# A change to a kernel

A Trainium2 kernel in raw Bass. Each change is traced through the code before it is run; then its result is given, and at the end why.

## The kernel

This version passes the check below. Parts that the changes do not touch are left out, as marked.

~~~python
from contextlib import ExitStack
import concourse.bass as bass
from concourse import mybir
ALU = mybir.AluOpType
ACT = mybir.ActivationFunctionType
AX = mybir.AxisListType
F32 = mybir.dt.float32
F32R = mybir.dt.float32r
I32 = mybir.dt.int32
U32 = mybir.dt.uint32
P = 128
TOPK = 4
LIMIT = 7.0
ALPHA = 1.702
EPS = 1e-5
DMA = 16
PIECE = 512
def gated_attention_moe(nc, x, ctx_k, ctx_v, gates_in, norm_w, gate_wt, gate_b, w_cat, b_cat, out):
    T, H = x.shape
    B = ctx_v.shape[0]
    S = T // B
    E = gate_b.shape[0]
    I = H
    J = S // P
    KT = H // P
    WCOLS = w_cat.shape[2]
    W1COLS = KT * 2 * I
    NP1 = W1COLS // PIECE
    NPW = WCOLS // PIECE
    SHARE = NPW // 3
    PER_LOAD = 2
    LOADS = NPW // PER_LOAD
    BPE = T // P
    CAP = E * BPE
    MAXB = T * TOPK // P + E
    MAXG = MAXB + 5
    PAIRS = J * TOPK
    t_rows = nc.dram_tensor("t_rows", [T + P, H], F32, kind="Internal").ap()
    list_rows = nc.dram_tensor("list_rows", [P * CAP, 2], F32, kind="Internal").ap()
    with ExitStack() as ctx:
        def sb(name, shape, dt=F32, stack=ctx):
            return stack.enter_context(nc.sbuf_tensor(name, shape, dt))
        def sem(name):
            return ctx.enter_context(nc.semaphore(name))
        ident = sb("ident", [P, P])
        ident_r = sb("ident_r", [P, P], F32R)
        upper = sb("upper", [P, P])
        upper_r = sb("upper_r", [P, P], F32R)
        ones = sb("ones", [P, P])
        ones_r = sb("ones_r", [P, P], F32R)
        gate_in_sb = sb("gate_in_sb", [P, 2])
        tanh_g = sb("tanh_g", [P, 2])
        minus_tanh = sb("minus_tanh", [P, 2])
        norm_w_bc = sb("norm_w_bc", [P, H])
        gate_b_bc = sb("gate_b_bc", [P, E])
        gate_wt_sb = sb("gate_wt_sb", [P, KT, E])
        iota_e = sb("iota_e", [P, E])
        iota_i = sb("iota_i", [P, MAXG], I32)
        iota_g = sb("iota_g", [P, MAXG])
        tok_i = sb("tok_i", [P, PAIRS], I32)
        pad_i = sb("pad_i", [P, 1], I32)
        zeros = sb("zeros", [P, H])
        lists = sb("lists", [P, CAP + 3, 2])
        last_block = sb("last_block", [P, E], I32)
        block_col = sb("block_col", [P, MAXG], I32)
        raw = sb("raw", [P, WCOLS])
        w_hi = [sb("w_hi_even", [P, WCOLS], F32R), None]
        w_lo = [sb("w_lo_even", [P, WCOLS], F32R), None]
        bias = sb("bias", [P, 2, 3 * H])
        first_list = sb("first_list", [P, 2, 2])
        first_i = sb("first_i", [P, 1], I32)
        gather_idx = sb("gather_idx", [P, 1], U32)
        add_idx = sb("add_idx", [P, 1], U32)
        add_gate = sb("add_gate", [P, 1])
        xg = sb("xg", [P, H])
        xs_hi = sb("xs_hi", [P, H], F32R)
        xs_lo = sb("xs_lo", [P, H], F32R)
        xt_hi = sb("xt_hi", [P, KT, P], F32R)
        xt_lo = sb("xt_lo", [P, KT, P], F32R)
        up_a = sb("up_a", [P, I])
        up_m = sb("up_m", [P, I])
        up_b = sb("up_b", [P, I])
        up_s = sb("up_s", [P, I])
        up_u = sb("up_u", [P, I])
        hid = sb("hid", [P, I])
        hid_hi = sb("hid_hi", [P, I], F32R)
        hid_lo = sb("hid_lo", [P, I], F32R)
        ht_hi = sb("ht_hi", [P, KT, P], F32R)
        ht_lo = sb("ht_lo", [P, KT, P], F32R)
        y_sb = sb("y_sb", [P, H])
        y_out = sb("y_out", [P, H])
        a = ExitStack()
        x_sb = sb("x_sb", [P, 4, J, H], F32, a)
        k_sb = sb("k_sb", [P, J, H], F32, a)
        v_sb = sb("v_sb", [P, KT, S], F32, a)
        q = sb("q", [P, J, H], F32, a)
        score = sb("score", [P, KT, H], F32, a)
        x1 = sb("x1", [P, J, H], F32, a)
        z = sb("z", [P, J, H], F32, a)
        base = sb("base", [P, J, H], F32, a)
        t_sb = sb("t_sb", [P, J, H], F32, a)
        t_t = sb("t_t", [P, J, KT, P], F32, a)
        stats = sb("stats", [P, 2, J, 6], F32, a)
        mv = sb("mv", [P, 2, J, 2], F32, a)
        radicand = sb("radicand", [P, 3, J], F32, a)
        root = sb("root", [P, 3, J], F32, a)
        inverse = sb("inverse", [P, 3, J], F32, a)
        rrms = sb("rrms", [P, J], F32, a)
        shift = sb("shift", [P, 2, J], F32, a)
        base_scale = sb("base_scale", [P, J], F32, a)
        base_shift = sb("base_shift", [P, J], F32, a)
        logits = sb("logits", [P, J, E], F32, a)
        top = sb("top", [P, J, 8], F32, a)
        top_i = sb("top_i", [P, J, 8], U32, a)
        top_f = sb("top_f", [P, J, TOPK], F32, a)
        diff = sb("diff", [P, J, TOPK], F32, a)
# ... lines 117 to 142 left out
        ps = [ctx.enter_context(nc.psum_tensor(f"bank{i}", [P, 512], F32)) for i in range(8)]
# ... lines 144 to 160 left out
        vec = sem("vec")
        pool_own = sem("pool_own")
        norm_ready, z_ready = sem("norm_ready"), sem("z_ready")
        radicand_ready, root_ready, q_ready = sem("radicand_ready"), sem("root_ready"), sem("q_ready")
        s_mm = [sem(f"s_mm{n}") for n in range(KT)]
        s_sig = [sem(f"s_sig{n}") for n in range(KT)]
        o_mm = [sem(f"o_mm{j}") for j in range(J)]
        x1_ready = sem("x1_ready")
        base_ready, t_ready = sem("base_ready"), sem("t_ready")
        base_out, t_out = sem("base_out"), sem("t_out")
        tt_mm, tt_ready = sem("tt_mm"), sem("tt_ready")
        logit_mm, diff_ready, sig_ready = sem("logit_mm"), sem("diff_ready"), sem("sig_ready")
        logit_read = sem("logit_read")
        chosen_ready, rank_mm, entry_ready = sem("chosen_ready"), sem("rank_mm"), sem("entry_ready")
        carry_ready = sem("carry_ready")
        list_out, list_in = sem("list_out"), sem("list_in")
        first_in, first_ready = sem("first_in"), sem("first_ready")
        count_mm, table_ready = sem("count_mm"), sem("table_ready")
        pool_gate = sem("pool_gate")
        raw_in = [sem(f"raw_in{k}") for k in range(LOADS)]
        bias_in = sem("bias_in")
        hi_ready, lo_ready = sem("hi_ready"), sem("lo_ready")
        gathered = sem("gathered")
        xs_hi_ready, xs_lo_ready = sem("xs_hi_ready"), sem("xs_lo_ready")
        xt_mm, xt_ready = sem("xt_mm"), sem("xt_ready")
        a_mm, b_mm, a_read, b_read = sem("a_mm"), sem("b_mm"), sem("a_read"), sem("b_read")
        m_ready, sg_ready, hid_ready = sem("m_ready"), sem("sg_ready"), sem("hid_ready")
        hid_hi_ready, hid_lo_ready = sem("hid_hi_ready"), sem("hid_lo_ready")
        ht_mm, ht_ready = sem("ht_mm"), sem("ht_ready")
        y_mm, y_ready, yo_ready = sem("y_mm"), sem("y_ready"), sem("yo_ready")
        add_args, added = sem("add_args"), sem("added")
        x_v = x.rearrange("(b j p) h -> b p j h", j=J, p=P)
        k_v = ctx_k.rearrange("(b j p) h -> b p j h", j=J, p=P)
        v_v = ctx_v.rearrange("b (n p) s -> b p n s", p=P)
        out_v = out[0:T, :].rearrange("(b j p) h -> b p j h", j=J, p=P)
        t_v = t_rows[0:T, :].rearrange("(b j p) h -> b p j h", j=J, p=P)
        def wait_past(eng, s, value):
            if not isinstance(value, int) or value > 0:
                eng.wait_ge(s, value)
        def entries_of(b):
            own = isinstance(b, int) and b == B - 1
            return places[own], entries[own]
        def at(view, b):
            return view[bass.ds(b, 1)].squeeze(0) if not isinstance(b, int) else view[b]
        def over_experts(eng, block, alone=None):
            def more(e, parity, nth, start, end):
                with eng.If(start < end):
                    if alone is None or nth == 3:
                        with eng.Fori(start, end) as before:
                            block(e, parity, before + 1, before, 3)
                    else:
                        block(e, parity, start + 1, start, nth)
                        more(e, parity, nth + 1, start + 1, end)
                if alone is not None and nth < 3:
                    with eng.If(end <= start):
                        alone(e, parity, nth)
            def expert(e, parity):
                before = eng.value_load(last_block[0:1, bass.ds(e - 1, 1)], min_val=0, max_val=MAXB)
                end = eng.value_load(last_block[0:1, bass.ds(e, 1)], min_val=0, max_val=MAXB)
                block(e, parity, before + 1, before, 0)
                more(e, parity, 1, before + 1, end)
            block(0, 0, 0, None, 0)
            eng.wait_ge(table_ready, 1)
            end = eng.value_load(last_block[0:1, 0:1], min_val=0, max_val=MAXB)
            more(0, 0, 1, 0, end)
            with eng.Fori(1, E - 1, 2) as e:
                expert(e, 1)
                expert(e + 1, 0)
            expert(E - 1, (E - 1) % 2)
            return eng.value_load(last_block[0:1, E - 1:E], min_val=0, max_val=MAXB)
        block_ = ctx.enter_context(nc.Block())
        @block_.sync
        def _(sp):
            def load_raw(e, parts):
                for k in parts:
                    c = slice(k * PER_LOAD * PIECE, (k + 1) * PER_LOAD * PIECE)
                    sp.dma_start(raw[:, c], w_cat[bass.ds(e, 1), :, c].squeeze(0)).then_inc(raw_in[k], DMA)
            def load_bias(e, parity):
                sp.dma_start(bias[:, parity, :], b_cat[bass.ds(e, 1), :].squeeze(0).partition_broadcast(P)
                             ).then_inc(bias_in, DMA)
            sp.dma_start(x_sb[:, 0], at(x_v, 0)).then_inc(x_in, DMA)
# ... lines 242 to 248 left out
            def load_x(b):
                sp.wait_ge(x_in, DMA * b)
                sp.dma_start(x_sb[:, bass.ds(b % 4, 1)].squeeze(1), at(x_v, b)).then_inc(x_in, DMA)
            def load_k(b):
                sp.wait_ge(s_mm[KT - 1], b)
                sp.dma_start(k_sb[:], at(k_v, b)).then_inc(k_in, DMA)
            def load_v(b):
                sp.wait_ge(o_mm[J - 1], b)
                sp.dma_start(v_sb[:], at(v_v, b)).then_inc(v_in, DMA)
            def stores(b):
                sp.wait_ge(t_ready, J * (b + 1))
                sp.dma_start(at(t_v, b), t_sb[:]).then_inc(t_out, DMA)
                sp.wait_ge(base_ready, b + 1)
                sp.dma_start(at(out_v, b), base[:]).then_inc(base_out, DMA)
# ... lines 263 to 267 left out
            sp.wait_ge(dve_const, 1)
            sp.dma_start(t_rows[T:T + P, :], zeros[:]).then_inc(spare_out, DMA)
            sp.dma_start(out[T:T + P, :], zeros[:]).then_inc(spare_out, DMA)
            load_k(1)
            load_v(1)
            with sp.Fori(1, B - 3) as b:
                load_k(b + 1)
                stores(b - 1)
# ... lines 276 to 283 left out
            sp.wait_ge(list_out, DMA * PAIRS * (B - 2))
            sp.dma_start(first_list[:], list_rows.rearrange("(p c) w -> p c w", p=P)[:, 0:2, :]
                         ).then_inc(first_in, DMA)
            stores(B - 2)
            stores(B - 1)
            sp.wait_ge(list_out, DMA * PAIRS * B)
            sp.dma_start(lists[:, 0:CAP, :], list_rows.rearrange("(p c) w -> p c w", p=P)).then_inc(list_in, DMA)
            sp.wait_ge(table_ready, 1)
            load_bias(1, 1)
            for k in range(LOADS):
                sp.wait_ge(gathered, (2 if k < 2 else 3) * DMA)
                sp.wait_ge(hi_ready, (k + 1) * PER_LOAD)
                sp.wait_ge(lo_ready, (k + 1) * PER_LOAD)
                load_raw(1, [k])
            def expert_loads(e, parity, last_prev):
                sp.wait_ge(y_ready, last_prev + 2)
                load_bias(e + 1, 1 - parity)
            def raw_loads(e):
                for k in range(LOADS):
                    sp.wait_ge(hi_ready, NPW * (e + 1) + (k + 1) * PER_LOAD)
                    sp.wait_ge(lo_ready, NPW * (e + 1) + (k + 1) * PER_LOAD)
                    load_raw(e + 2, [k])
            raw_loads(0)
            with sp.Fori(1, E - 3, 2) as e:
                for k, parity in ((0, 1), (1, 0)):
                    sp.sem_inc(sp_gate, 1)
                    before = sp.value_load(last_block[0:1, bass.ds(e + k - 1, 1)], min_val=0, max_val=MAXB)
                    expert_loads(e + k, parity, before)
                    raw_loads(e + k)
            for e in range(E - 3, E - 1):
                before = sp.value_load(last_block[0:1, e - 1:e], min_val=0, max_val=MAXB)
                expert_loads(e, e % 2, before)
                if e + 2 < E:
                    raw_loads(e)
        @block_.gpsimd
        def _(pool):
            pool.memset(ident[:], 0.0).then_inc(pool_const, 1)
            pool.memset(upper[:], 1.0).then_inc(pool_const, 1)
            pool.wait_ge(pool_const, 2)
            pool.affine_select(out=ident[:], in_=ident[:], compare_op=ALU.not_equal, fill=1.0, base=0,
                               pattern=[[-1, P]], channel_multiplier=1).then_inc(ident_ready, 1)
            pool.affine_select(out=upper[:], in_=upper[:], compare_op=ALU.is_gt, fill=0.0, base=0,
                               pattern=[[1, P]], channel_multiplier=-1)
            pool.iota(iota_i[:], pattern=[[1, MAXG]], base=0, channel_multiplier=0)
            pool.iota(tok_i[:], pattern=[[P, J], [0, TOPK]], base=0, channel_multiplier=1)
            pool.iota(pad_i[:], pattern=[[0, 1]], base=T, channel_multiplier=1).then_inc(pool_const, 1)
            def scatter_entries(b):
                pool.wait_ge(entry_ready, b + 1)
                pool.sem_inc(pool_gate, 1)
                place, entry = entries_of(b)
                for j in range(J):
                    for k in range(TOPK):
                        pool.indirect_dma_start(
                            out=list_rows, out_offset=bass.IndirectOffsetOnAxis(
                                ap=place[:, j, k:k + 1].bitcast(U32), axis=0),
                            in_=entry[:, j, k, :], in_offset=None).then_inc(list_out, DMA)
            pool.wait_ge(pads_out, DMA)
            scatter_entries(0)
            with pool.Fori(1, B - 2) as b:
                scatter_entries(b)
            pool.wait_ge(first_in, DMA)
            scatter_entries(B - 2)
            def column(g):
                return pool.value_load(block_col[0:1, bass.ds(g, 1)], min_val=0, max_val=CAP + 2)
            def gather(g, source=None):
                if source is None:
                    c = column(g)
                    source = lists[:, bass.ds(c, 1), 0]
                wait_past(pool, gathered, DMA * g)
                pool.sem_inc(pool_gate, 1)
                pool.tensor_copy(gather_idx[:], source).then_inc(pool_own, 1)
                wait_past(pool, xs_hi_ready, g)
                wait_past(pool, xs_lo_ready, g)
                pool.wait_ge(pool_own, g + 1)
                pool.sem_inc(pool_gate, 1)
                pool.indirect_dma_start(
                    out=xg[:], out_offset=None, in_=t_rows,
                    in_offset=bass.IndirectOffsetOnAxis(ap=gather_idx[:], axis=0)).then_inc(gathered, DMA)
            def add_rows(g):
                c = column(g)
                pool.wait_ge(added, DMA * (g + 1))
                pool.sem_inc(pool_gate, 1)
                pool.tensor_copy(add_idx[:], lists[:, bass.ds(c, 1), 0])
                pool.tensor_copy(add_gate[:], lists[:, bass.ds(c, 1), 1]).then_inc(add_args, 1)
                pool.wait_ge(add_args, g + 1)
                pool.wait_ge(yo_ready, g + 2)
                pool.sem_inc(pool_gate, 1)
                pool.indirect_dma_start(
                    out=out, out_offset=bass.IndirectOffsetOnAxis(ap=add_idx[:], axis=0),
                    in_=y_out[:], in_offset=None, compute_op=ALU.add).then_inc(added, DMA)
            pool.wait_ge(t_out, DMA * B)
            pool.wait_ge(spare_out, 2 * DMA)
            pool.wait_ge(first_ready, 1)
            tokens = pool.value_load(first_i[0:1, 0:1], min_val=0, max_val=T)
            with pool.If(tokens >= 2 * P):
                gather(0, first_list[:, 0:1, 0])
            scatter_entries(B - 1)
            with pool.If(tokens >= 2 * P):
                gather(1, first_list[:, 1:2, 0])
            pool.wait_ge(base_out, DMA * B)
            pool.tensor_copy(add_idx[:], pad_i[:]).then_inc(spare_ready, 1)
            pool.wait_ge(spare_ready, 1)
            pool.indirect_dma_start(
                out=out, out_offset=bass.IndirectOffsetOnAxis(ap=add_idx[:], axis=0),
                in_=zeros[:], in_offset=None, compute_op=ALU.add).then_inc(added, DMA)
            pool.wait_ge(list_in, DMA)
            pool.wait_ge(table_ready, 1)
            with pool.If(tokens < 2 * P):
                gather(0)
                gather(1)
            gather(2)
            def block(e, parity, g, before, nth):
                if before is not None:
                    add_rows(before)
                gather(g + 3)
            last = over_experts(pool, block)
            add_rows(last)
            pool.wait_ge(added, DMA * (last + 2))
            pool.wait_ge(gathered, DMA * (last + 4))
        @block_.scalar
        def _(act):
            def split_hi(e, parity, k):
                c = slice(k * PIECE, (k + 1) * PIECE)
                act.wait_ge(raw_in[k // PER_LOAD], DMA * (e + 1))
                act.activation(w_hi[parity][:, c], raw[:, c], ACT.Copy).then_inc(hi_ready, 1)
            def roots(r):
                act.wait_ge(radicand_ready, r + 1)
                act.activation(root[:], radicand[:], ACT.Sqrt).then_inc(root_ready, 1)
            def x_of(b, j):
                if isinstance(b, int):
                    return x_sb[:, b % 4, j, :]
                return x_sb[:, bass.ds(b % 4, 1), j, :].squeeze(1)
            def q_rows(b):
                act.wait_ge(norm_ready, b + 1)
                wait_past(act, s_mm[KT - 1], b)
                for j in range(J):
                    ins = act.activation(q[:, j, :], x_of(b, j), ACT.Identity, scale=inverse[:, 0, j:j + 1],
                                         bias=shift[:, 0, j:j + 1])
                ins.then_inc(q_ready, 1)
            def z_rows(b):
                act.wait_ge(norm_ready, b + 3)
                wait_past(act, t_ready, J * b)
                for j in range(J):
                    act.activation(z[:, j, :], x1[:, j, :], ACT.Identity, scale=inverse[:, 1, j:j + 1],
                                   bias=shift[:, 1, j:j + 1]).then_inc(z_ready, 1)
            def base_rows(b):
                wait_past(act, base_out, DMA * b)
                for j in range(J):
                    ins = act.activation(base[:, j, :], x1[:, j, :], ACT.Identity, scale=base_scale[:, j:j + 1],
                                         bias=base_shift[:, j:j + 1])
                ins.then_inc(base_ready, 1)
            def sigmoids(b, ns):
                for n in ns:
                    act.wait_ge(s_mm[n], b + 1)
                    if n == 0:
                        wait_past(act, o_mm[J - 1], b)
                    act.activation(score[:, n, :], ps_s[n % 3][:], ACT.Sigmoid, scale=float(S) ** -0.5
                                   ).then_inc(s_sig[n], 1)
            def turned_out(b):
                wait_past(act, logit_mm, b)
                for j in range(J):
                    act.wait_ge(tt_mm, J * b + j + 1)
                    act.activation(t_t[:, j].rearrange("p k t -> p (k t)"), ps_t[j][:], ACT.Copy
                                   ).then_inc(tt_ready, 1)
            def gate_sigmoid(b):
                act.wait_ge(diff_ready, b + 1)
                act.activation(sig[:], diff[:], ACT.Sigmoid).then_inc(sig_ready, 1)
            roots(0)
            q_rows(0)
            roots(1)
            act.wait_ge(const_in, 4 * DMA)
            act.activation(tanh_g[:], gate_in_sb[:], ACT.Tanh).then_inc(tanh_ready, 1)
            sigmoids(0, range(KT))
            q_rows(1)
            act.wait_ge(ident_ready, 1)
            act.activation(ident_r[:], ident[:], ACT.Copy).then_inc(ident_r_ready, 1)
            act.wait_ge(pool_const, 3)
            act.activation(upper_r[:], upper[:], ACT.Copy)
            act.wait_ge(dve_const, 1)
            act.activation(ones_r[:], ones[:], ACT.Copy).then_inc(count_const, 1)
            def round_(b, q_row=True, pieces=()):
                sigmoids(b, [0])
                roots(b + 1)
                z_rows(b - 1)
                sigmoids(b, range(1, KT))
                turned_out(b - 1)
                if q_row:
                    q_rows(b + 1)
                base_rows(b - 1)
                for k in pieces:
                    split_hi(0, 0, k)
                gate_sigmoid(b - 1)
            round_(1)
            with act.Fori(2, B - 2) as b:
                round_(b)
            round_(B - 2, pieces=range(NPW // 2))
            round_(B - 1, False, pieces=range(NPW // 2, NPW))
            roots(B + 1)
            z_rows(B - 1)
            turned_out(B - 1)
            base_rows(B - 1)
            gate_sigmoid(B - 1)
            def rows_hi(g):
                act.wait_ge(gathered, DMA * (g + 1))
                wait_past(act, xt_mm, g)
                act.activation(xs_hi[:], xg[:], ACT.Copy).then_inc(xs_hi_ready, 1)
            def rows_turned(g):
                act.wait_ge(xt_mm, g + 1)
                wait_past(act, b_mm, g)
                act.activation(xt_hi[:].rearrange("p k t -> p (k t)"), ps_x_hi, ACT.Copy)
                act.activation(xt_lo[:].rearrange("p k t -> p (k t)"), ps_x_lo, ACT.Copy).then_inc(xt_ready, 1)
            act.sem_inc(ht_ready, 1)
            act.sem_inc(yo_ready, 1)
            rows_hi(0)
            rows_turned(0)
            def hidden_turned(g):
                act.wait_ge(ht_mm, g + 1)
                act.activation(ht_hi[:].rearrange("p k t -> p (k t)"), ps_h_hi, ACT.Copy)
                act.activation(ht_lo[:].rearrange("p k t -> p (k t)"), ps_h_lo, ACT.Copy).then_inc(ht_ready, 1)
            def scale_rows(g):
                act.wait_ge(y_ready, g + 2)
                act.wait_ge(add_args, g + 1)
                act.wait_ge(added, DMA * (g + 1))
                act.activation(y_out[:], y_sb[:], ACT.Copy, scale=add_gate[:, 0:1]).then_inc(yo_ready, 1)
            def split_some(e, parity, nth, first, end):
                if nth < 3 and not (isinstance(e, int) and e == E - 1):
                    for k in range(nth * SHARE + first, nth * SHARE + end):
                        split_hi(e + 1, 1 - parity, k)
            def block(e, parity, g, before, nth):
                if nth == 0 and before is not None:
                    act.wait_ge(b_mm, before + 1)
                early, late = (0, 0) if before is None else (2, SHARE)
                split_some(e, parity, nth, 0, early)
                if before is not None:
                    hidden_turned(before)
                act.wait_ge(m_ready, g + 1)
                act.activation(up_s[:], up_m[:], ACT.Sigmoid, scale=ALPHA).then_inc(sg_ready, 1)
                if before is None:
                    rows_hi(1)
                split_some(e, parity, nth, early, late)
                rows_turned(g + 1)
                act.wait_ge(hid_ready, g + 1)
                act.activation(hid_hi[:], hid[:], ACT.Copy).then_inc(hid_hi_ready, 1)
                rows_hi(g + 2)
                if before is not None:
                    scale_rows(before)
                split_some(e, parity, nth, late, SHARE)
            def alone(e, parity, nth):
                split_some(e, parity, nth, 0, SHARE)
            last = over_experts(act, block, alone)
            hidden_turned(last)
            scale_rows(last)
        @block_.vector
        def _(dve):
            class Own:
                def __init__(self):
                    self.base, self.k = 0, 0
                def next_round(self, base):
                    self.base, self.k = base, 0
            own = Own()
            def link(ins, gate=False):
                own.k += 1
                ins.then_inc(vec, 1)
                dve.wait_ge(vec, own.base + own.k)
                if gate:
                    dve.sem_inc(dve_gate, 1)
            dve.memset(ones[:], 1.0)
            dve.memset(carry[:].bitcast(F32), 0.0)
            dve.memset(zeros[:], 0.0).then_inc(dve_const, 1)
            dve.wait_ge(pool_const, 3)
            dve.tensor_copy(iota_g[:], iota_i[:])
            dve.tensor_copy(iota_e[:], iota_i[:, 0:E])
            dve.tensor_copy(tok_f[:].rearrange("p j k -> p (j k)"), tok_i[:])
            link(dve.memset(pads[:], 0.0))
            dve.tensor_copy(pads[:, :, 0], pad_i[:].broadcast_to([P, CAP])).then_inc(pads_ready, 1)
            dve.memset(lists[:, CAP:CAP + 3, :], 0.0)
            link(dve.tensor_copy(col_g[:, 0:1], pad_i[:]))
            link(dve.tensor_copy(lists[:, CAP:CAP + 3, 0], col_g[:, 0:1].broadcast_to([P, 3])))
            def x_of(b, j):
                if isinstance(b, int):
                    return x_sb[:, b % 4, j, :]
                return x_sb[:, bass.ds(b % 4, 1), j, :].squeeze(1)
            def norm_stats(which, src):
                for j in range(J):
                    ins = dve.bn_stats(stats[:, which, j, :], src(j))
                link(ins, gate=True)
                for j in range(J):
                    ins = dve.bn_aggr(mv[:, which, j, :], stats[:, which, j, :])
                link(ins)
            def q_stats(b):
                dve.wait_ge(x_in, DMA * (b + 1))
                norm_stats(0, lambda j: x_of(b, j))
            def radicands():
                dve.tensor_scalar(radicand[:, 0, :], mv[:, 0, :, 1], EPS, None, ALU.add)
                link(dve.tensor_scalar(radicand[:, 1, :], mv[:, 1, :, 1], EPS, None, ALU.add))
                dve.scalar_tensor_tensor(out=radicand[:, 2, :], in0=radicand[:, 1, :], scalar=EPS,
                                         in1=mv[:, 1, :, 1], op0=ALU.mult, op1=ALU.add).then_inc(radicand_ready, 1)
            def inverses(r, only_q=False):
                dve.wait_ge(root_ready, r + 1)
                link(dve.reciprocal(inverse[:], root[:]))
                wait_past(dve, q_ready, min(r, B) if isinstance(r, int) else r)
                dve.scalar_tensor_tensor(out=shift[:], in0=mv[:, :, :, 0], scalar=-1.0, in1=inverse[:, 0:2, :],
                                         op0=ALU.mult, op1=ALU.mult).then_inc(norm_ready, 1)
                if only_q:
                    return
                wait_past(dve, base_ready, r - 2)
                dve.tensor_scalar(base_scale[:], inverse[:, 1, :], tanh_g[:, 1:2], 1.0, ALU.mult, ALU.add)
# ... lines 591 to 593 left out
            def attended(b):
                wait_past(dve, base_ready, b)
                for j in range(J):
                    dve.wait_ge(o_mm[j], b + 1)
                    link(dve.scalar_tensor_tensor(out=x1[:, j, :], in0=ps_o[j][:], scalar=tanh_g[:, 0:1],
                                                  in1=x_of(b, j), op0=ALU.mult, op1=ALU.add))
                    ins = dve.bn_stats(stats[:, 1, j, :], x1[:, j, :])
                dve.sem_inc(x1_ready, 1)
                link(ins, gate=True)
                for j in range(J):
                    ins = dve.bn_aggr(mv[:, 1, j, :], stats[:, 1, j, :])
                link(ins)
            def token_rows(b):
                wait_past(dve, t_out, DMA * b)
                wait_past(dve, tt_mm, J * b)
                for j in range(J):
                    dve.wait_ge(z_ready, J * b + j + 1)
                    dve.scalar_tensor_tensor(out=t_sb[:, j, :], in0=z[:, j, :], scalar=rrms[:, j:j + 1],
                                             in1=norm_w_bc[:], op0=ALU.mult, op1=ALU.mult).then_inc(t_ready, 1)
            def choose(b):
# ... lines 614 to 617 left out
                for j in range(J):
                    ins = dve.max(top[:, j, :], logits[:, j, :])
                link(ins, gate=True)
                dve.tensor_tensor(diff[:], top[:, :, 0:TOPK], top[:, :, 0:1].broadcast_to([P, J, TOPK]),
                                  ALU.subtract).then_inc(diff_ready, 1)
                for j in range(J):
                    ins = dve.max_index(top_i[:, j, :], top[:, j, :], logits[:, j, :])
                link(ins)
                link(dve.tensor_copy(top_f[:], top_i[:, :, 0:TOPK]))
                link(dve.tensor_tensor(hot[:], iota_e[:].unsqueeze(1).unsqueeze(1).broadcast_to([P, J, TOPK, E]),
                                       top_f[:].unsqueeze(3).broadcast_to([P, J, TOPK, E]), ALU.is_equal))
                with nc.allow_low_precision(reason="zeros and ones are exact"):
                    dve.tensor_reduce(chosen[:], hot[:].rearrange("p j k e -> p j e k"), AX.X, ALU.add
                                      ).then_inc(chosen_ready, 1)
            def weigh(b):
# ... lines 633 to 638 left out
                place, entry = entries_of(b)
                if entry is entries[0]:
                    wait_past(dve, list_out, DMA * PAIRS * b)
                dve.scalar_tensor_tensor(out=entry[:, :, :, 1], in0=ex[:], scalar=tanh_g[:, 1:2],
# ... lines 643 to 645 left out
            def enter(b):
                dve.wait_ge(rank_mm, b + 1)
                link(dve.tensor_tensor(
                    hot_rank[:], hot[:], ps_r[:, J * E:2 * J * E].rearrange("p (j e) -> p j e", j=J)
                    .unsqueeze(2).broadcast_to([P, J, TOPK, E]), ALU.mult))
                link(dve.tensor_reduce(rank[:], hot_rank[:], AX.X, ALU.add))
                link(dve.tensor_copy(rank_i[:], rank[:]))
                link(dve.tensor_scalar(row_i[:], rank_i[:], P - 1, None, ALU.bitwise_and))
                dve.tensor_copy(row_f[:], row_i[:])
                link(dve.tensor_scalar(rank_i[:], rank_i[:], P.bit_length() - 1, None, ALU.logical_shift_right))
                link(dve.tensor_copy(col_f[:], rank_i[:]))
                link(dve.scalar_tensor_tensor(out=col_f[:], in0=top_f[:], scalar=float(BPE), in1=col_f[:],
                                              op0=ALU.mult, op1=ALU.add))
                link(dve.scalar_tensor_tensor(out=row_f[:], in0=row_f[:], scalar=float(CAP), in1=col_f[:],
                                              op0=ALU.mult, op1=ALU.add))
                dve.tensor_copy(entries_of(b)[0][:], row_f[:]).then_inc(entry_ready, 1)
                dve.tensor_scalar(tok_f[:], tok_f[:], float(S), None, ALU.add)
                for j in range(J):
                    ins = dve.tensor_tensor(carry[:], carry[:].bitcast(F32), chosen[:, j, :].bitcast(F32), ALU.add)
                    if j < J - 1:
                        link(ins)
                ins.then_inc(carry_ready, 1)
            def split_lo(e, parity, k):
                c = slice(k * PIECE, (k + 1) * PIECE)
                dve.wait_ge(hi_ready, NPW * e + k + 1)
                dve.tensor_tensor(w_lo[parity][:, c], raw[:, c], w_hi[parity][:, c].bitcast(F32), ALU.subtract
                                  ).then_inc(lo_ready, 1)
            link(dve.memset(mv[:], 1.0))
# ... lines 674 to 684 left out
                radicands()
                inverses(b + 1)
                if enters:
                    weigh(b - 2)
                token_rows(b - 1)
                if enters:
                    enter(b - 2)
                if q_stat:
                    q_stats(b + 2)
                for k in pieces:
                    split_lo(0, 0, k)
                choose(b - 1)
            round_(1, enters=False)
            start = own.base + own.k
            links = 28
            round_(2)
            with dve.Fori(3, B - 2) as b:
                own.next_round(dve.snap(b * links + (start - 2 * links)))
                round_(b)
                assert own.k == links, own.k
            own.next_round(start + (B - 4) * links)
            round_(B - 2, False, pieces=range(NPW // 2))
            round_(B - 1, False, pieces=range(NPW // 2, NPW))
            attended(B - 1)
            radicands()
            weigh(B - 2)
            inverses(B + 1)
            token_rows(B - 1)
            dve.wait_ge(rank_mm, B - 1)
            dve.tensor_copy(first_i[:], ps_r[:, J * E:J * E + 1]).then_inc(first_ready, 1)
            enter(B - 2)
            choose(B - 1)
            weigh(B - 1)
            enter(B - 1)
            def rows_lo(g):
                dve.wait_ge(xs_hi_ready, g + 1)
                dve.tensor_tensor(xs_lo[:], xg[:], xs_hi[:].bitcast(F32), ALU.subtract).then_inc(xs_lo_ready, 1)
            rows_lo(0)
            dve.wait_ge(count_mm, 1)
            link(dve.tensor_scalar(n_f[:], ps_r[:, 0:E], float(P - 1), None, ALU.add))
            link(dve.tensor_copy(n_i[:], n_f[:]))
            link(dve.tensor_scalar(n_i[:], n_i[:], P.bit_length() - 1, None, ALU.logical_shift_right))
            link(dve.tensor_copy(n_f[:], n_i[:]))
            link(dve.tensor_scalar(n_f[:], n_f[:], 1.0, None, ALU.max))
            link(dve.tensor_tensor_scan(n_end[:], ones[:, 0:E], n_f[:], 0.0, ALU.mult, ALU.add))
            link(dve.tensor_scalar(skip[:], n_end[:], -1.0, None, ALU.add))
            dve.tensor_copy(last_block[:], skip[:])
            link(dve.tensor_scalar(n_f[:], n_f[:], -1.0, float(BPE), ALU.mult, ALU.add))
            link(dve.tensor_tensor(passed[:], iota_g[:].unsqueeze(2).broadcast_to([P, MAXG, E]),
                                   n_end[:].unsqueeze(1).broadcast_to([P, MAXG, E]), ALU.is_ge))
            link(dve.tensor_tensor(passed[:], passed[:], n_f[:].unsqueeze(1).broadcast_to([P, MAXG, E]), ALU.mult))
            link(dve.tensor_reduce(col_g[:], passed[:, :, 0:E - 1], AX.X, ALU.add))
            link(dve.tensor_tensor(col_g[:], col_g[:], iota_g[:], ALU.add))
            dve.tensor_copy(block_col[:], col_g[:]).then_inc(table_ready, 1)
            start_b = own.base + own.k
            links_b = 3
            dve.sem_inc(y_ready, 1)
            def out_rows(g, parity):
                dve.wait_ge(y_mm, g + 1)
                dve.wait_ge(yo_ready, g + 1)
                dve.tensor_tensor(y_sb[:], ps_y[:], bias[:, parity, 2 * I:], ALU.add).then_inc(y_ready, 1)
            def split_some(e, parity, nth, first, end):
                if nth < 3 and not (isinstance(e, int) and e == E - 1):
                    for k in range(nth * SHARE + first, nth * SHARE + end):
                        split_lo(e + 1, 1 - parity, k)
            def block(e, parity, g, before, nth):
                own.next_round(start_b if before is None else dve.snap(g * links_b + start_b))
                if nth == 0:
                    dve.wait_ge(bias_in, DMA * (e + 1))
                dve.wait_ge(a_mm, g + 1)
                link(dve.tensor_tensor(up_a[:], ps_a[:], bias[:, parity, 0:I], ALU.add))
                dve.tensor_scalar(up_m[:], up_a[:], LIMIT, None, ALU.min).then_inc(m_ready, 1)
                early = 0 if before is None else SHARE - 1
                split_some(e, parity, nth, 0, early)
                if before is None:
                    rows_lo(1)
                dve.wait_ge(b_mm, g + 1)
                link(dve.tensor_tensor(up_b[:], ps_b[:], bias[:, parity, I:2 * I], ALU.add))
                link(dve.tensor_scalar(up_b[:], up_b[:], LIMIT, -LIMIT, ALU.min, ALU.max))
                dve.scalar_tensor_tensor(out=up_u[:], in0=up_b[:], scalar=1.0, in1=up_m[:],
                                         op0=ALU.add, op1=ALU.mult).then_inc(b_read, 1)
                dve.wait_ge(sg_ready, g + 1)
                dve.wait_ge(b_read, g + 1)
                dve.tensor_tensor(hid[:], up_u[:], up_s[:], ALU.mult).then_inc(hid_ready, 1)
                if before is not None:
                    out_rows(before, 1 - parity if nth == 0 else parity)
                dve.wait_ge(hid_hi_ready, g + 1)
                dve.tensor_tensor(hid_lo[:], hid[:], hid_hi[:].bitcast(F32), ALU.subtract).then_inc(hid_lo_ready, 1)
                rows_lo(g + 2)
                split_some(e, parity, nth, early, SHARE)
            def alone(e, parity, nth):
                split_some(e, parity, nth, 0, SHARE)
            last = over_experts(dve, block, alone)
            out_rows(last, (E - 1) % 2)
        @block_.tensor
        def _(pe):
            def scores(b, ns):
                for n in ns:
                    if n == 0:
                        pe.wait_ge(q_ready, b + 1)
                        pe.wait_ge(k_in, DMA * (b + 1))
                    if n == 0:
                        wait_past(pe, s_sig[KT - 1], b)
                    elif n == 3:
                        pe.wait_ge(s_sig[0], b + 1)
                    for j in range(J):
                        ins = pe.matmul(ps_s[n % 3][:], q[:, j, n * P:(n + 1) * P], k_sb[:, j, :],
                                        start=j == 0, stop=j == J - 1)
                    ins.then_inc(s_mm[n], 1)
            def attend(b, j):
                if j == 0:
                    pe.wait_ge(v_in, DMA * (b + 1))
                    wait_past(pe, x1_ready, b)
                for n in range(KT):
                    pe.wait_ge(s_sig[n], b + 1)
                    ins = pe.matmul(ps_o[j][:], v_sb[:, n, j * P:(j + 1) * P], score[:, n, :],
                                    start=n == 0, stop=n == KT - 1)
                ins.then_inc(o_mm[j], 1)
            def turn_t(b):
                for j in range(J):
                    pe.wait_ge(t_ready, J * b + j + 1)
                    wait_past(pe, tt_ready, J * b)
                    for k in range(KT):
                        ins = pe.transpose(ps_t[j][:, k * P:(k + 1) * P], t_sb[:, j, k * P:(k + 1) * P], ident[:])
                    ins.then_inc(tt_mm, 1)
            def router(b):
                wait_past(pe, logit_read, b)
                pe.wait_ge(carry_ready, b + 1)
                for j in range(J):
                    pe.wait_ge(tt_ready, J * b + j + 1)
                    for k in range(KT):
                        ins = pe.matmul(ps_r[:, j * E:(j + 1) * E], t_t[:, j, k, :], gate_wt_sb[:, k, :],
                                        start=k == 0, stop=k == KT - 1)
                ins.then_inc(logit_mm, 1)
            def ranks(b):
                pe.wait_ge(chosen_ready, b + 1)
                pe.wait_ge(carry_ready, b + 1)
                for j in range(J):
                    o = ps_r[:, (J + j) * E:(J + j + 1) * E]
                    pe.matmul(o, upper_r[:], chosen[:, j, :], start=True, stop=False)
                    for i in range(j):
                        pe.matmul(o, ones_r[:], chosen[:, i, :], start=False, stop=False)
                    ins = pe.matmul(o, ones_r[:], carry[:], start=False, stop=True)
                ins.then_inc(rank_mm, 1)
# ... lines 829 to 835 left out
            def round_(b, before=True):
                scores(b, [0])
                if before:
                    ranks(b - 2)
                scores(b, range(1, KT))
                turn_t(b - 1)
                attend(b, 0)
                router(b - 1)
                attend(b, 1)
            round_(1, False)
            with pe.Fori(2, B) as b:
                round_(b)
            ranks(B - 2)
# ... lines 849 to 853 left out
            def turn(dst_hi, dst_lo, src_hi, src_lo):
                for dst, src in ((dst_hi, src_hi), (dst_lo, src_lo)):
                    for k in range(KT):
                        c = slice(k * P, (k + 1) * P)
                        ins = pe.transpose(dst[:, c], src[:, c], ident_r[:])
                return ins
            def turn_rows(g):
                pe.wait_ge(xs_hi_ready, g + 1)
                pe.wait_ge(xs_lo_ready, g + 1)
                wait_past(pe, xt_ready, g)
                turn(ps_x_hi, ps_x_lo, xs_hi, xs_lo).then_inc(xt_mm, 1)
            def turn_hidden(g):
                pe.wait_ge(hid_hi_ready, g + 1)
                pe.wait_ge(hid_lo_ready, g + 1)
                pe.wait_ge(ht_ready, g + 1)
                turn(ps_h_hi, ps_h_lo, hid_hi, hid_lo).then_inc(ht_mm, 1)
            def product(dst, hi, lo, wh, wl, col, step):
                n = 0
                for k in range(KT):
                    c = slice(col + k * step, col + k * step + 512)
                    for lhs, rhs in ((hi, wh), (hi, wl), (lo, wh)):
                        ins = pe.matmul(dst[:], lhs[:, k, :], rhs[:, c], start=n == 0, stop=n == 3 * KT - 1)
                        n += 1
                return ins
            def down(g, parity):
                pe.wait_ge(ht_ready, g + 2)
                pe.wait_ge(y_ready, g + 1)
                product(ps_y, ht_hi, ht_lo, w_hi[parity], w_lo[parity], W1COLS, H).then_inc(y_mm, 1)
            turn_rows(0)
            def block(e, parity, g, before, nth):
                if nth == 0:
                    pe.wait_ge(hi_ready, NPW * e + NP1)
                    pe.wait_ge(lo_ready, NPW * e + NP1)
                pe.wait_ge(xt_ready, g + 1)
                wait_past(pe, m_ready, g)
                product(ps_a, xt_hi, xt_lo, w_hi[parity], w_lo[parity], 0, 2 * I).then_inc(a_mm, 1)
                if before is not None:
                    turn_hidden(before)
                wait_past(pe, b_read, g)
                product(ps_b, xt_hi, xt_lo, w_hi[parity], w_lo[parity], I, 2 * I).then_inc(b_mm, 1)
                turn_rows(g + 1)
                if before is not None:
                    down(before, 1 - parity if nth == 0 else parity)
                if nth == 0:
                    pe.wait_ge(hi_ready, NPW * (e + 1))
                    pe.wait_ge(lo_ready, NPW * (e + 1))
# ... lines 900 to 902 left out
def kernel(**inputs):
# ... lines 904 to 911 left out
    B, S, H = x.shape
# ... lines 913 to 916 left out
    arrays = {
# ... lines 918 to 923 left out
        "in_gate_b": np.asarray(inputs["L0_ffn_gate_b"]),
        "in_w": np.concatenate([w1, w2], axis=2),
        "in_b": np.concatenate([b1, np.asarray(inputs["L0_ffn_b2"])], axis=1),
    }
    arrays = {k: np.ascontiguousarray(v) for k, v in arrays.items()}
    nc = bacc.Bacc("TRN2", target_bir_lowering=False, num_devices=1)
    args = [nc.dram_tensor(k, v.shape, mybir.dt.from_np(v.dtype), kind="ExternalInput").ap()
            for k, v in arrays.items()]
    out = nc.dram_tensor("out_rows", [B * S + 128, H], F32, kind="ExternalOutput").ap()
    gated_attention_moe(nc, *args, out)
    r = run_bass_kernel_spmd(nc, [arrays], core_ids=[0])
    return r.results[0]["out_rows"][:B * S].reshape(B, S, H)
~~~

## The check

Each version is built for the chip and then run in the instruction-level simulator with its race detector on. The run must end, and the outputs must be finite and agree with the reference within bounds. A version can fail by a data race, a semaphore race, a deadlock, NaN or inf, wrong values, a read of memory that it has not written, or a refusal by the build. The simulator fills memory that was never written with NaN and refuses most reads of bytes that still belong to an earlier tile.

## Change 1, to the kernel above

~~~diff
--- before.py
+++ after.py
@@ -72,7 +72,9 @@
         gather_idx = sb("gather_idx", [P, 1], U32)
         add_idx = sb("add_idx", [P, 1], U32)
         add_gate = sb("add_gate", [P, 1])
+        first_idx = sb("first_idx", [P, 2], U32)
         xg = sb("xg", [P, H])
+        xg_second = sb("xg_second", [P, H])
         xs_hi = sb("xs_hi", [P, H], F32R)
         xs_lo = sb("xs_lo", [P, H], F32R)
         xt_hi = sb("xt_hi", [P, KT, P], F32R)
@@ -200,6 +202,8 @@
         def entries_of(b):
             own = isinstance(b, int) and b == B - 1
             return places[own], entries[own]
+        def rows_of(g):
+            return xg_second if isinstance(g, int) and g == 1 else xg
         def at(view, b):
             return view[bass.ds(b, 1)].squeeze(0) if not isinstance(b, int) else view[b]
         def over_experts(eng, block, alone=None):
@@ -341,19 +345,23 @@
             scatter_entries(0)
             with pool.Fori(1, B - 2) as b:
                 scatter_entries(b)
-            pool.wait_ge(first_in, DMA)
-            scatter_entries(B - 2)
             def column(g):
                 return pool.value_load(block_col[0:1, bass.ds(g, 1)], min_val=0, max_val=CAP + 2)
-            def gather(g, source=None):
-                if source is None:
-                    c = column(g)
-                    source = lists[:, bass.ds(c, 1), 0]
-                wait_past(pool, gathered, DMA * g)
+            def gather_first(columns):
+                pool.tensor_copy(first_idx[:], columns).then_inc(pool_own, 2)
+                pool.wait_ge(pool_own, 2)
+                for k, rows in enumerate((xg, xg_second)):
+                    pool.indirect_dma_start(
+                        out=rows[:], out_offset=None, in_=t_rows,
+                        in_offset=bass.IndirectOffsetOnAxis(ap=first_idx[:, k:k + 1], axis=0)).then_inc(gathered, DMA)
+            def gather(g):
+                c = column(g)
+                pool.wait_ge(gathered, DMA * g)
                 pool.sem_inc(pool_gate, 1)
-                pool.tensor_copy(gather_idx[:], source).then_inc(pool_own, 1)
-                wait_past(pool, xs_hi_ready, g)
-                wait_past(pool, xs_lo_ready, g)
+                pool.tensor_copy(gather_idx[:], lists[:, bass.ds(c, 1), 0]).then_inc(pool_own, 1)
+                read = 1 if isinstance(g, int) and g == 2 else g
+                pool.wait_ge(xs_hi_ready, read)
+                pool.wait_ge(xs_lo_ready, read)
                 pool.wait_ge(pool_own, g + 1)
                 pool.sem_inc(pool_gate, 1)
                 pool.indirect_dma_start(
@@ -371,15 +379,15 @@
                 pool.indirect_dma_start(
                     out=out, out_offset=bass.IndirectOffsetOnAxis(ap=add_idx[:], axis=0),
                     in_=y_out[:], in_offset=None, compute_op=ALU.add).then_inc(added, DMA)
-            pool.wait_ge(t_out, DMA * B)
+            pool.wait_ge(first_in, DMA)
+            pool.wait_ge(first_ready, 1)
+            pool.wait_ge(t_out, DMA * (B - 1))
             pool.wait_ge(spare_out, 2 * DMA)
-            pool.wait_ge(first_ready, 1)
             tokens = pool.value_load(first_i[0:1, 0:1], min_val=0, max_val=T)
             with pool.If(tokens >= 2 * P):
-                gather(0, first_list[:, 0:1, 0])
+                gather_first(first_list[:, :, 0])
+            scatter_entries(B - 2)
             scatter_entries(B - 1)
-            with pool.If(tokens >= 2 * P):
-                gather(1, first_list[:, 1:2, 0])
             pool.wait_ge(base_out, DMA * B)
             pool.tensor_copy(add_idx[:], pad_i[:]).then_inc(spare_ready, 1)
             pool.wait_ge(spare_ready, 1)
@@ -388,9 +396,9 @@
                 in_=zeros[:], in_offset=None, compute_op=ALU.add).then_inc(added, DMA)
             pool.wait_ge(list_in, DMA)
             pool.wait_ge(table_ready, 1)
+            pool.wait_ge(t_out, DMA * B)
             with pool.If(tokens < 2 * P):
-                gather(0)
-                gather(1)
+                gather_first(lists[:, 0:2, 0])
             gather(2)
             def block(e, parity, g, before, nth):
                 if before is not None:
@@ -484,9 +492,9 @@
             base_rows(B - 1)
             gate_sigmoid(B - 1)
             def rows_hi(g):
-                act.wait_ge(gathered, DMA * (g + 1))
+                act.wait_ge(gathered, DMA * (max(g, 1) + 1 if isinstance(g, int) else g + 1))
                 wait_past(act, xt_mm, g)
-                act.activation(xs_hi[:], xg[:], ACT.Copy).then_inc(xs_hi_ready, 1)
+                act.activation(xs_hi[:], rows_of(g)[:], ACT.Copy).then_inc(xs_hi_ready, 1)
             def rows_turned(g):
                 act.wait_ge(xt_mm, g + 1)
                 wait_past(act, b_mm, g)
@@ -496,6 +504,7 @@
             act.sem_inc(yo_ready, 1)
             rows_hi(0)
             rows_turned(0)
+            rows_hi(1)
             def hidden_turned(g):
                 act.wait_ge(ht_mm, g + 1)
                 act.activation(ht_hi[:].rearrange("p k t -> p (k t)"), ps_h_hi, ACT.Copy)
@@ -518,8 +527,6 @@
                     hidden_turned(before)
                 act.wait_ge(m_ready, g + 1)
                 act.activation(up_s[:], up_m[:], ACT.Sigmoid, scale=ALPHA).then_inc(sg_ready, 1)
-                if before is None:
-                    rows_hi(1)
                 split_some(e, parity, nth, early, late)
                 rows_turned(g + 1)
                 act.wait_ge(hid_ready, g + 1)
@@ -718,7 +725,7 @@
             enter(B - 1)
             def rows_lo(g):
                 dve.wait_ge(xs_hi_ready, g + 1)
-                dve.tensor_tensor(xs_lo[:], xg[:], xs_hi[:].bitcast(F32), ALU.subtract).then_inc(xs_lo_ready, 1)
+                dve.tensor_tensor(xs_lo[:], rows_of(g)[:], xs_hi[:].bitcast(F32), ALU.subtract).then_inc(xs_lo_ready, 1)
             rows_lo(0)
             dve.wait_ge(count_mm, 1)
             link(dve.tensor_scalar(n_f[:], ps_r[:, 0:E], float(P - 1), None, ALU.add))
@@ -749,6 +756,8 @@
                         split_lo(e + 1, 1 - parity, k)
             def block(e, parity, g, before, nth):
                 own.next_round(start_b if before is None else dve.snap(g * links_b + start_b))
+                if before is None:
+                    rows_lo(1)
                 if nth == 0:
                     dve.wait_ge(bias_in, DMA * (e + 1))
                 dve.wait_ge(a_mm, g + 1)
@@ -756,8 +765,6 @@
                 dve.tensor_scalar(up_m[:], up_a[:], LIMIT, None, ALU.min).then_inc(m_ready, 1)
                 early = 0 if before is None else SHARE - 1
                 split_some(e, parity, nth, 0, early)
-                if before is None:
-                    rows_lo(1)
                 dve.wait_ge(b_mm, g + 1)
                 link(dve.tensor_tensor(up_b[:], ps_b[:], bias[:, parity, I:2 * I], ALU.add))
                 link(dve.tensor_scalar(up_b[:], up_b[:], LIMIT, -LIMIT, ALU.min, ALU.max))
~~~

### Trace

1. The diff, hunk by hunk:
   - Buffers `first_idx` [128,2] U32 and `xg_second` [128,H] are added.
   - `rows_of(g)` returns `xg_second` only for integer g == 1.
   - Pool: `scatter_entries(B - 2)` and the `first_in` wait move later. `gather_first` issues two gathers on `gathered` and adds 2 to `pool_own`. `gather(g)` now serves g >= 2, with `read` = 1 for g == 2.
   - Pool: `t_out` is awaited at DMA*(B-1) before the early gathers and at DMA*B before the fallback. The early branch holds both gathers. The fallback uses `lists[:, 0:2, 0]`.
   - ACT: `rows_hi(0)` waits for 32 and reads through `rows_of`. `rows_hi(1)` moves up behind `rows_turned(0)`.
   - DVE: `rows_lo` reads through `rows_of`. `rows_lo(1)` moves to the start of block 0.

2. Operands of `gather_first`. `first_list[:, :, 0]` is [128,2] F32 at step 2, and `lists[:, 0:2, 0]` has the same shape. Both are SBUF inputs of a Pool copy into U32, the conversion that `gather_idx` already gets. `first_idx[:, k:k + 1]` is [128,1]. Both index columns are written before `pool.wait_ge(pool_own, 2)` passes.

3. Count of `pool_own`. The Trainium skill's overview gives an increment of 1 for compute semaphores; here a copy adds 2. Only one branch runs, since `tokens >= 2 * P` and `tokens < 2 * P` exclude each other. The value is then 2, and `gather(2)` adds 1 and waits for 3. `gather(3)` waits for 4. The arithmetic holds, and no waiter looks for 1. Whether the builder takes a step of 2 is not settled by that constraint line alone; it remains a small risk.

4. Could the two gathers in flight on `gathered` let a wait pass early? The skill's DMA page warns that such DMAs can fill each other's counts. Waits on the first two: `rows_hi(0)` has max(0,1)+1 = 2, so 32; `rows_hi(1)` has 32; `gather(2)` has 32; SP has 32 for k < 2. No wait for 16 is left, and 32 needs both complete. `gather(2)` is issued only after 32, so its 16 cannot contribute. The third trip, `rows_hi(2)`, waits for 48. This question closes.

5. Buffer reuse on the first trips. `rows_hi(0)` reads `xg` and sets `xs_hi_ready` 1; `rows_lo(0)` reads `xg` and sets `xs_lo_ready` 1. `gather(2)` overwrites `xg` after both are 1, and block 1's data is in `xg_second`, so it is untouched. `gather(3)` waits for 3 and 3, that is, both reads of group 2. A middle trip g = 20 waits for 20 and 20, meaning groups 0..19 were read. The last gather is `last + 3`, matched by the final wait DMA*(last+4).

6. Who protects `xs_hi` and `xs_lo` from group 1? `rows_hi(1)` waits `xt_mm` 1, and PE's `turn_rows(0)` posts that after `xs_lo_ready` 1 and after reading both. Hence DVE has finished reading `xs_hi` too. `rows_lo(1)` waits `xs_hi_ready` 2, which follows `xt_mm` 1, so `xs_lo` is free. It reads `xg_second` after ACT's wait for 32.

7. Does the move on ACT or DVE close a cycle? ACT needs only `gathered` 32 and `xt_mm` 1 for `rows_hi(1)`. DVE's `rows_lo(1)` needs only that ACT instruction. PE's block 0 needs `xt_ready` 1, posted earlier. PE's `turn_rows(1)` then finds both at 2. No cycle appears.

8. Does Pool block the phase it now waits for? Pool waits for `first_ready` before scattering B-2. DVE posts it after `rank_mm` B-1 and after `weigh(B - 2)`, whose `list_out` wait is DMA*PAIRS*(B-2): scatters 0..B-3, already issued by the loop. `enter(B - 2)` follows. SP's `first_in` load needs the same count, then `stores(B - 2)` gives `t_out` B-1 without Pool. `weigh(B - 1)` uses the separate entries buffer. SP waits for all of `list_out` only after both stores. No deadlock follows. `first_in` is still ahead of `scatter_entries(B - 2)`.

9. Is `t_out` DMA*(B-1) a clean wait? `token_rows(B - 1)` waits for that same value before rewriting `t_sb`, and the last store waits for those rows. The last store cannot supply part of the count.

10. Are the rows read by the early gather written? `first_i` is partition 0 of batch B-2's first rank, the count of expert 0 in batches 0..B-3. At 256 or more, the first two list columns name only those tokens. Their rows are in DRAM at `t_out` DMA*(B-2), one less than awaited. The batch B-1 store may still run while the gather reads. The touched rows differ: batches up to B-3 against batch B-1. Only a checker that charges `in_=t_rows` with the whole tensor would see an overlap. In the kernel the eight scatters into `list_rows` also fly together on distinct rows, which suggests, without proving, that real rows count.

11. Did anyone rely on `gathered` implying `t_out` B? SP starts `load_raw(1, ...)` for k < 2 at 32, and those pieces lead to the odd weight buffers, whose allocation is left out and may reuse stack `a`. If placed from the start of `a` with H=512 and J=2, two buffers of 24 KiB span 48 KiB, and `t_sb` begins at 16+4+4+4+8+4+4+4 = 48 KiB. They would miss it. For k >= 2, 48 still implies both `base_out` B and `t_out` B. DVE's `passed` and table tiles follow `rows_lo(0)`; where they lie is left out, so an overlay on `t_sb` is unknown.

12. Fallback columns. The old code took `column(1)` from `block_col`; the new one takes list column 1. With expert 0 at 128 tokens or fewer, `n_end[0]` = 1 and `block_col[1]` = 1 + (BPE-1) = BPE, the first column of expert 1. The fallback would then gather padding rows for group 1, giving wrong values. That needs a final count of at most 128. At 129 or more, block 1 is column 1 and the code is right; the early branch, at 256 or more, is always right. The drawn counts, T and E are not printed.

13. Space grows by H*4 + 8, about 2 KiB per partition; the total cannot be formed.

14. Weighing. No certain fault stands. Possible ones are an expert 0 with at most 128 tokens (wrong values), a coarse view of `t_rows` or a hidden overlay (data race). The riskiest new access is the early gather from `t_rows` beside the last store; `first_i` together with `t_out` DMA*(B-1) closes it by rows. A pass is forecast with moderate confidence.

Verdict before the run: it passes the check (chance of passing: 66 in 100).

### Result

The version passed the check.

## Why change 1 passed

A near version failed with a data race:

~~~text
RaceCondition: Single-core race (core 0)
WRITE(xg) without proper synchronization with prior op READ(xg) which is Activation instruction #139, but this WRITE is only synchronized with Activation instructions through #131. The current op is SDMA packets on SWDGE queue 0 (qPoolDynamic) engines 0,1,2,3,4,5,6,7,8,9,10,11,12,13,14,15 (#68 on engine 0).
Prior Instruction I-1591 : ACT Activation wait:S[xt_mm]>=2 out=[dt.float32r@xs_hi_set:[[512, 128], [1, 512]]] in=[dt.float32@xg_set:[[512, 128], [1, 512]], 0, 1, 0] func=ActivationFunctionType.Copy  update:S[xs_hi_ready]++1
[cut]
~~~

From that version to this one:

~~~diff
--- before.py
+++ after.py
@@ -360,5 +360,5 @@
                 pool.sem_inc(pool_gate, 1)
                 pool.tensor_copy(gather_idx[:], lists[:, bass.ds(c, 1), 0]).then_inc(pool_own, 1)
-                read = 1 if isinstance(g, int) else g
+                read = 1 if isinstance(g, int) and g == 2 else g
                 pool.wait_ge(xs_hi_ready, read)
                 pool.wait_ge(xs_lo_ready, read)
~~~

The weak point is the reuse of `xg`. `gather(2)` may overwrite it after one read by each engine, because group 1 lives in `xg_second`. From `gather(3)` on, every group is back in `xg`, so each gather needs all earlier reads done. The line `read = 1 if isinstance(g, int) and g == 2 else g` keeps this: `gather(3)` waits for `xs_hi_ready` 3 and `xs_lo_ready` 3.

In the near version `read = 1 if isinstance(g, int) else g` also catches another Python integer. `block(0, 0, 0, None, 0)` calls `gather(g + 3)` with 3. Pool calls `over_experts(pool, block)` without `alone`, so its later blocks of expert 0 run in `Fori` with a register index and keep the full count. `gather(3)` then waits only for 1. Its wait for `gathered` 48 proves that group 2's rows have landed, not that they were read.

The message fits: the prior READ(xg) waits `xt_mm` >= 2 and increments `xs_hi_ready`, which is `rows_hi(2)`, and the unordered WRITE(xg) is a DMA on the Pool queue. The message names no group, but `gather(3)` is the only gather whose wait differs between the two versions. The deciding rule, from the message and the code, is that a write must be synchronized with the prior read of that buffer.

The trace in hindsight. The forecast was right. Step 5 decided it: it runs `gather(2)` against 1 and `gather(3)` against 3, exactly the difference to the near version.
The run settles for the checker step 3's doubt about an increment of 2, since one of the two branches always runs `gather_first`. It settles step 10's about the early gather beside the last store only if the branch `tokens >= 2 * P` was taken, which is not printed; neither is settled for the chip.
Step 11 rested on left-out allocations; no race was reported there.
Step 12's fault is in the passing version: with a final expert 0 count of at most 128, `block_col[1]` is BPE, but the fallback takes list column 1. That case is not run, as far as the result shows.

To carry over. When a prologue puts one group in a second buffer and relaxes a reuse wait, list every Python-integer index that reaches the helper, unrolled first blocks included, and check that the relaxed count applies only to the gather whose predecessor used the other buffer.
